# Interleaving the two edge-list sorts on the Vector engine and the Tensor engine, with a second pair of list buffers

A Trainium2 kernel in raw Bass, reviewed for correctness before it was run.

## The reference

~~~python
import numpy as np
import jax
import jax.numpy as jnp
def _softmax(x, axis=-1):
    return jax.nn.softmax(x, axis=axis)
def _gelu(x):
    return jax.nn.gelu(x, approximate=True)
def _silu(x):
    return jax.nn.silu(x)
def _sigmoid(x):
    return jax.nn.sigmoid(x)
def _layernorm(x, axis=-1, eps=1e-05):
    m = jnp.mean(x, axis=axis, keepdims=True)
    v = jnp.var(x, axis=axis, keepdims=True)
    return (x - m) / jnp.sqrt(v + eps)
def _scatter_add(tgt, idx, src, axis=0):
    return tgt.at[idx].add(src)
def _segment_sum(src, seg, n):
    return jax.ops.segment_sum(src, seg, n)
kernel_name = 'mk_gnn_preln_d4_gnn_r16_04ef42'
def setup_inputs(seed: int=0):
    np.random.seed(seed)
    _w = jnp.asarray
    def _rec_inputs():
        import jax
        import jax.numpy as jnp
        _gk = jax.random.key(seed)
        x = -0.0005121 + 1.001 * jax.random.normal(jax.random.fold_in(_gk, 1), (3125, 64), jnp.float32)
        src = jax.random.randint(jax.random.fold_in(_gk, 2), (100000,), 0, 3125, jnp.int32)
        dst = jax.random.randint(jax.random.fold_in(_gk, 3), (100000,), 0, 3125, jnp.int32)
        _o = jnp.argsort(dst, stable=True)
        src = src[_o]
        dst = dst[_o]
        edge_attr_64 = -8.16379e-05 + 0.999858 * jax.random.normal(jax.random.fold_in(_gk, 12), (100000, 64), jnp.float32)
        return (x, src, dst, edge_attr_64)
    x, src, dst, edge_attr_64 = _rec_inputs()
    def _L0_gnn_setup():
        import jax, jax.numpy as jnp
        import numpy as np
        N = 3125
        E = 50000
        DIN = 64
        DEMB = 64
        H = 4
        DH = DEMB // H
        DFFN = DIN
        SLOPE = 0.2
        key = jax.random.key(seed)
        ks = jax.random.split(key, 9)
        s = 0.05
        return {'node_attr': jax.random.normal(ks[0], (N, DIN), jnp.float32), 'edge_index': jax.random.randint(ks[1], (E, 2), 0, N, dtype=jnp.int32), 'Wl': jax.random.normal(ks[2], (DEMB, DIN), jnp.float32) * s, 'Wr': jax.random.normal(ks[3], (DEMB, DIN), jnp.float32) * s, 'att': jax.random.normal(ks[4], (1, H, DH), jnp.float32) * s, 'W1': jax.random.normal(ks[5], (DFFN, DEMB + DIN), jnp.float32) * s, 'b1': jnp.zeros((DFFN,), jnp.float32), 'W2': jax.random.normal(ks[6], (DEMB, DFFN), jnp.float32) * s, 'b2': jnp.zeros((DEMB,), jnp.float32)}
    _L0_gnn_all = _L0_gnn_setup()
    _L0_gnn_in = {k: v for k, v in _L0_gnn_all.items() if k in ('Wl', 'Wr', 'att', 'W1', 'b1', 'W2', 'b2')}
    del _L0_gnn_all
    def _L1_gnn_setup():
        import jax, jax.numpy as jnp
        import numpy as np
        N = 6250
        E = 100000
        D = 64
        key = jax.random.key(seed)
        ks = jax.random.split(key, 6)
        scale = 1.0 / np.sqrt(3 * D)
        return {'h_e': jax.random.normal(ks[0], (N, D), dtype=jnp.float32), 'h_r': jax.random.normal(ks[1], (E, D), dtype=jnp.float32), 'W1': jax.random.normal(ks[2], (3 * D, D), dtype=jnp.float32) * scale, 'b1': jnp.zeros((D,), dtype=jnp.float32), 'W2': jax.random.normal(ks[3], (3 * D, D), dtype=jnp.float32) * scale, 'b2': jnp.zeros((D,), dtype=jnp.float32), 'edge_index': jax.random.randint(ks[4], (2, E), 0, N, dtype=jnp.int64)}
    _L1_gnn_all = _L1_gnn_setup()
    _L1_gnn_in = {k: v for k, v in _L1_gnn_all.items() if k in ('W1', 'b1', 'W2', 'b2')}
    del _L1_gnn_all
    def _L2_gnn_setup():
        import jax, jax.numpy as jnp
        import numpy as np
        V = 6250
        E = 100000
        C_IN = 64
        C_OUT = 64
        key = jax.random.key(seed)
        k1, k2, k3, k4, k5 = jax.random.split(key, 5)
        features = jax.random.normal(k1, (V, C_IN), dtype=jnp.float32)
        src = jax.random.randint(k2, (E,), 0, V, dtype=jnp.int32)
        tgt = jnp.sort(jax.random.randint(k3, (E,), 0, V, dtype=jnp.int32))
        W = jax.random.normal(k4, (C_OUT, 2 * C_IN), dtype=jnp.float32) * (1.0 / np.sqrt(2 * C_IN))
        b = jax.random.normal(k5, (C_OUT,), dtype=jnp.float32) * 0.01
        return {'features': features, 'src': src, 'tgt': tgt, 'W': W, 'b': b}
    _L2_gnn_all = _L2_gnn_setup()
    _L2_gnn_in = {k: v for k, v in _L2_gnn_all.items() if k in ('W', 'b')}
    del _L2_gnn_all
    def _L3_gnn_setup():
        import jax, jax.numpy as jnp
        import numpy as np
        N, E, D, H = (3125, 31250, 64, 8)
        LN_EPS = 1e-05
        SM_EPS = 1e-16
        SLOPE = 0.2
        def layer_norm(x, g, b):
            mu = jnp.mean(x, axis=-1, keepdims=True)
            var = jnp.mean((x - mu) ** 2, axis=-1, keepdims=True)
            return (x - mu) * jax.lax.rsqrt(var + LN_EPS) * g + b
        key = jax.random.key(seed)
        ks = jax.random.split(key, 12)
        glorot = lambda k, shape: jax.random.normal(k, shape, jnp.float32) * np.sqrt(2.0 / (shape[0] + shape[-1]))
        return {'x': jax.random.normal(ks[0], (N, D), jnp.float32), 'edge_index': jax.random.randint(ks[1], (2, E), 0, N, jnp.int64), 'W_att': glorot(ks[2], (D, H * D)), 'att_src': glorot(ks[3], (H, D)), 'att_dst': glorot(ks[4], (H, D)), 'bias_att': jnp.zeros((D,), jnp.float32), 'W1': glorot(ks[5], (D, 2 * D)), 'b1': jnp.zeros((2 * D,), jnp.float32), 'W2': glorot(ks[6], (2 * D, D)), 'b2': jnp.zeros((D,), jnp.float32), 'ln1_g': jnp.ones((D,), jnp.float32), 'ln1_b': jnp.zeros((D,), jnp.float32), 'ln2_g': jnp.ones((D,), jnp.float32), 'ln2_b': jnp.zeros((D,), jnp.float32)}
    _L3_gnn_all = _L3_gnn_setup()
    _L3_gnn_in = {k: v for k, v in _L3_gnn_all.items() if k in ('W_att', 'att_src', 'att_dst', 'bias_att', 'W1', 'b1', 'W2', 'b2', 'ln1_g', 'ln1_b', 'ln2_g', 'ln2_b')}
    del _L3_gnn_all
    return {'x': x, 'src': src, 'dst': dst, 'edge_attr_64': edge_attr_64, 'L0_gnn_Wl': _L0_gnn_in['Wl'], 'L0_gnn_Wr': _L0_gnn_in['Wr'], 'L0_gnn_att': _L0_gnn_in['att'], 'L0_gnn_W1': _L0_gnn_in['W1'], 'L0_gnn_b1': _L0_gnn_in['b1'], 'L0_gnn_W2': _L0_gnn_in['W2'], 'L0_gnn_b2': _L0_gnn_in['b2'], 'L1_gnn_W1': _L1_gnn_in['W1'], 'L1_gnn_b1': _L1_gnn_in['b1'], 'L1_gnn_W2': _L1_gnn_in['W2'], 'L1_gnn_b2': _L1_gnn_in['b2'], 'L2_gnn_W': _L2_gnn_in['W'], 'L2_gnn_b': _L2_gnn_in['b'], 'L3_gnn_W_att': _L3_gnn_in['W_att'], 'L3_gnn_att_src': _L3_gnn_in['att_src'], 'L3_gnn_att_dst': _L3_gnn_in['att_dst'], 'L3_gnn_bias_att': _L3_gnn_in['bias_att'], 'L3_gnn_W1': _L3_gnn_in['W1'], 'L3_gnn_b1': _L3_gnn_in['b1'], 'L3_gnn_W2': _L3_gnn_in['W2'], 'L3_gnn_b2': _L3_gnn_in['b2'], 'L3_gnn_ln1_g': _L3_gnn_in['ln1_g'], 'L3_gnn_ln1_b': _L3_gnn_in['ln1_b'], 'L3_gnn_ln2_g': _L3_gnn_in['ln2_g'], 'L3_gnn_ln2_b': _L3_gnn_in['ln2_b']}
def reference(x, src, dst, edge_attr_64, L0_gnn_Wl, L0_gnn_Wr, L0_gnn_att, L0_gnn_W1, L0_gnn_b1, L0_gnn_W2, L0_gnn_b2, L1_gnn_W1, L1_gnn_b1, L1_gnn_W2, L1_gnn_b2, L2_gnn_W, L2_gnn_b, L3_gnn_W_att, L3_gnn_att_src, L3_gnn_att_dst, L3_gnn_bias_att, L3_gnn_W1, L3_gnn_b1, L3_gnn_W2, L3_gnn_b2, L3_gnn_ln1_g, L3_gnn_ln1_b, L3_gnn_ln2_g, L3_gnn_ln2_b):
    import jax
    import jax.numpy as jnp
    def _L0_gnn_ref(node_attr, edge_index, Wl, Wr, att, W1, b1, W2, b2):
        import jax, jax.numpy as jnp
        import numpy as np
        N = 3125
        E = 50000
        DIN = 64
        DEMB = 64
        H = 4
        DH = DEMB // H
        DFFN = DIN
        SLOPE = 0.2
        ngl = (node_attr @ Wl.T).reshape(N, H, DH)
        ngr = (node_attr @ Wr.T).reshape(N, H, DH)
        idx = jnp.concatenate([edge_index, edge_index[:, ::-1]], axis=0)
        src, dst = (idx[:, 0], idx[:, 1])
        gl = ngl[src]
        gr = ngr[dst]
        score = (att * jax.nn.leaky_relu(gl + gr, SLOPE)).sum(-1)
        m = jax.ops.segment_max(score, src, num_segments=N)
        ex = jnp.exp(score - m[src])
        denom = jax.ops.segment_sum(ex, src, num_segments=N)
        alpha = ex / (denom[src] + 1e-16)
        out = jax.ops.segment_sum(gr * alpha[:, :, None], src, num_segments=N)
        out = out.reshape(N, H * DH)
        h = jnp.concatenate([out, node_attr], axis=1)
        h = jax.nn.gelu(h @ W1.T + b1, approximate=False)
        return h @ W2.T + b2
    def _L1_gnn_ref(h_e, h_r, W1, b1, W2, b2, edge_index):
        import jax, jax.numpy as jnp
        import numpy as np
        N = 6250
        E = 100000
        D = 64
        src = edge_index[0]
        dst = edge_index[1]
        n = h_e.shape[0]
        deg = jax.ops.segment_sum(jnp.ones((src.shape[0],), h_e.dtype), dst, num_segments=n)
        inv_deg = (1.0 / jnp.maximum(deg, 1.0))[:, None]
        nbr_r = jax.ops.segment_sum(h_r, dst, num_segments=n) * inv_deg
        def layer(h, W, b):
            nbr_x = jax.ops.segment_sum(h[src], dst, num_segments=n) * inv_deg
            z = jnp.concatenate([h, nbr_x, nbr_r], axis=1)
            return jax.nn.relu(z @ W + b)
        h = layer(h_e, W1, b1)
        h = layer(h, W2, b2)
        return h
    def _L2_gnn_ref(features, src, tgt, W, b):
        import jax, jax.numpy as jnp
        import numpy as np
        V = 6250
        E = 100000
        C_IN = 64
        C_OUT = 64
        num_v = features.shape[0]
        local = features[tgt]
        nbr = features[src]
        x = jnp.concatenate([local, nbr - local], axis=-1)
        y = jnp.einsum('ec,oc->eo', x, W) + b
        s = jax.ops.segment_sum(y, tgt, num_segments=num_v)
        cnt = jax.ops.segment_sum(jnp.ones((y.shape[0],), y.dtype), tgt, num_segments=num_v)
        cnt = cnt[:, None]
        return jnp.where(cnt > 0, s / jnp.maximum(cnt, 1.0), 0.0)
    def _L3_gnn_ref(x, edge_index, W_att, att_src, att_dst, bias_att, W1, b1, W2, b2, ln1_g, ln1_b, ln2_g, ln2_b):
        import jax, jax.numpy as jnp
        import numpy as np
        N, E, D, H = (3125, 31250, 64, 8)
        LN_EPS = 1e-05
        SM_EPS = 1e-16
        SLOPE = 0.2
        def layer_norm(x, g, b):
            mu = jnp.mean(x, axis=-1, keepdims=True)
            var = jnp.mean((x - mu) ** 2, axis=-1, keepdims=True)
            return (x - mu) * jax.lax.rsqrt(var + LN_EPS) * g + b
        n = x.shape[0]
        h = (x @ W_att).reshape(n, H, D)
        a_src = jnp.einsum('nhc,hc->nh', h, att_src)
        a_dst = jnp.einsum('nhc,hc->nh', h, att_dst)
        loops = jnp.arange(n, dtype=edge_index.dtype)
        src = jnp.concatenate([edge_index[0], loops])
        dst = jnp.concatenate([edge_index[1], loops])
        e = a_src[src] + a_dst[dst]
        e = jnp.where(e > 0, e, SLOPE * e)
        m = jax.ops.segment_max(e, dst, num_segments=n)
        e = jnp.exp(e - m[dst])
        s = jax.ops.segment_sum(e, dst, num_segments=n)
        alpha = e / (s[dst] + SM_EPS)
        msg = alpha[:, :, None] * h[src]
        out = jax.ops.segment_sum(msg, dst, num_segments=n)
        att_out = out.mean(axis=1) + bias_att
        x1 = layer_norm(att_out + x, ln1_g, ln1_b)
        ff = jax.nn.relu(x1 @ W1 + b1) @ W2 + b2
        return layer_norm(ff + x1, ln2_g, ln2_b)
    edge_index = jnp.stack([src, dst])
    edge_index_t = jnp.stack([src, dst], axis=1)
    h = jnp.maximum(_layernorm(x, axis=-1), 0.0)
    x = x + _L0_gnn_ref(h, edge_index_t, L0_gnn_Wl, L0_gnn_Wr, L0_gnn_att, L0_gnn_W1, L0_gnn_b1, L0_gnn_W2, L0_gnn_b2)
    h = jnp.maximum(_layernorm(x, axis=-1), 0.0)
    x = x + _L1_gnn_ref(h, edge_attr_64, L1_gnn_W1, L1_gnn_b1, L1_gnn_W2, L1_gnn_b2, edge_index)
    h = jnp.maximum(_layernorm(x, axis=-1), 0.0)
    x = x + _L2_gnn_ref(h, src, dst, L2_gnn_W, L2_gnn_b)
    h = jnp.maximum(_layernorm(x, axis=-1), 0.0)
    x = x + _L3_gnn_ref(h, edge_index, L3_gnn_W_att, L3_gnn_att_src, L3_gnn_att_dst, L3_gnn_bias_att, L3_gnn_W1, L3_gnn_b1, L3_gnn_W2, L3_gnn_b2, L3_gnn_ln1_g, L3_gnn_ln1_b, L3_gnn_ln2_g, L3_gnn_ln2_b)
    return x
_drawn_inputs = setup_inputs
def setup_inputs(seed=0):
    import zlib
    import numpy as np
    out = dict(_drawn_inputs(seed))
    spreads = {'L0_gnn_b1': (0.0, 0.353),
     'L0_gnn_b2': (0.0, 0.1),
     'L1_gnn_b1': (0.0, 0.299),
     'L1_gnn_b2': (0.0, 0.1),
     'L3_gnn_bias_att': (0.0, 0.1),
     'L3_gnn_b1': (0.0, 0.1),
     'L3_gnn_b2': (0.0, 0.1),
     'L3_gnn_ln1_g': (1.0, 0.2),
     'L3_gnn_ln1_b': (0.0, 0.1),
     'L3_gnn_ln2_g': (1.0, 0.2),
     'L3_gnn_ln2_b': (0.0, 0.1)}
    factors = {'L0_gnn_Wl': 8.0,
     'L0_gnn_Wr': 4.015,
     'L0_gnn_att': 8.0,
     'L2_gnn_b': 6.508,
     'L3_gnn_att_src': 8.0,
     'L3_gnn_att_dst': 8.0}
    for name, (base, spread) in spreads.items():
        noise = np.random.default_rng([zlib.crc32(name.encode()), seed]).standard_normal(out[name].shape)
        drawn = base * np.exp(spread * noise) if base else spread * noise
        out[name] = jnp.asarray(drawn.astype(out[name].dtype))
    for name, factor in factors.items():
        out[name] = (out[name] * factor).astype(out[name].dtype)
    return out
~~~

## The kernel before

This version passed the check below.

Parts that the change does not touch are left out, as marked.

~~~python
import concourse.bass as bass
from concourse import mybir
from contextlib import ExitStack
import numpy as np
N, D, E = 3125, 64, 100000
P = 128
NC = -(-N // P)
NF = N // P
NR = N - NF * P
NP = NC * P
EP = P
EC = 784
EF = E // EP
EX = E - EF * EP
GT = 8
NG = E // (GT * P) + NC
NT = NG * GT
assert NG % 4 == 2 and NG <= P
assert EX == 32 and EC - GT < EF < EC and EC % (2 * GT) == 0 and EC % 28 == 0
NG0 = 2 * NG
NTS = NT + NC * GT
FULL = E // (GT * P)
SG = EC // (2 * GT)
SG1 = 6
EC1 = SG1 * 2 * GT
REC = 72
EPS, SLOPE = 1e-5, 0.2
VA = 4
LL = 10
SWL = 1 << LL
NGB = GT * P // P
KEYEND = (NC << 19) | 4095
RP, RB, RK = 216, 8, 4
RH = RB // 2
TB = RB * RK
NBL = RP // RB
NB0, NB3 = 2 * NBL, NBL
ROWS = P * RP
MW = 2 * TB + 3 * RB
W0, W3 = D + 2 * 4, 8 * D + 2 * 8
LOW = -1e29
assert RK * ROWS >= E + (RK - 1) * N and NBL * RB == RP and EC + NC * RK <= SWL
BIG = 1e30
H0, H3 = 4, 8
SW = 2048
BT = 16
NU = 272
TE = 2 * P
NTL = NU * 4
MT = 2 * NTL
NKB = -(-NTL // P)
LASTP = NTL - (NKB - 1) * P
CELLS = NC * NC
NOV = NTL - CELLS
OVB = 29
SLOTS = CELLS + OVB * BT
HB = 13
NBS = 2 * NC
OVG = OVB * BT // 4
RING = 9
PARTS = (slice(0, 16), slice(16, NC))
LEAD = 4
CORDER = [2 * c for c in range(LEAD)] + [2 * c + 1 for c in range(LEAD)] + list(range(2 * LEAD, NBS))
OVERS = [range(t, min(t + 2, OVB)) for t in range(0, OVB, 2)]
# ... lines 65 to 74 left out
ITEMS = list(turn_order())
DURING = 1 + max(k for k, (what, _) in enumerate(ITEMS) if what == "over")
ADVANCE, FORM = 37, 39
KP = 14
NCW = NC + NC % 2
ULR = (0, 4, 8, 12, 15, 19, 23, 27, 30, 34, 34)
LAST = NB0 - 10
FIRST = 16
SORTED_IN, SORT_FRONT = 8, 104
ENDS = (slice(0, 8), slice(8, 16), slice(16, NC))
UP3 = list(enumerate([(k * 512, k * 512 + 512) for k in range(4)] + [(2048 + k * 384, 2432 + k * 384) for k in range(3)]))
UNITS_AT, KEYS_AT = SORTED_IN + 6, SORTED_IN + 4
# ... lines 87 to 89 left out
def build(nc, t, out):
    F, I, U, BF = mybir.dt.float32, mybir.dt.int32, mybir.dt.uint32, mybir.dt.bfloat16
    ALU, ACT, AX = mybir.AluOpType, mybir.ActivationFunctionType, mybir.AxisListType.X
    ctx = ExitStack()
    with ctx:
        def sb(name, shape, dt=F):
            return ctx.enter_context(nc.sbuf_tensor(name, shape, dt))
        def pst(name, shape):
            return ctx.enter_context(nc.psum_tensor(name, shape, F))
        def sem(name):
            return ctx.enter_context(nc.semaphore(name))
        rec = nc.dram_tensor("rec_dram", (P * NTS + (EC - EF) * P, REC), F).ap()
        recv = rec[0:P * NTS, :].rearrange("(p t) f -> p t f", p=P)
        lin = nc.dram_tensor("lin_dram", (2, P * SWL), F).ap()
        meta = nc.dram_tensor("meta_dram", (P, NB0, MW), F).ap()
        own0 = nc.dram_tensor("own0_dram", (P * 2 * RP + 2 * NP, D), F).ap()
        own3 = nc.dram_tensor("own3_dram", (P * RP + NP, H3), F).ap()
        rows0 = nc.dram_tensor("rows0_dram", (P * 2 * RP + 2 * P + 1, W0), F).ap()
        rows3 = nc.dram_tensor("rows3_dram", (P * RP + P + 1, W3), F).ap()
        tab = [nc.dram_tensor(f"tab{k}_dram", (NP, w), F).ap() for k, w in ((0, D + H0), (1, D + H3))]
        tabl = nc.dram_tensor("tabl_dram", (NP, D), F).ap()
        tabd = nc.dram_tensor("tabd_dram", (NP, H3), F).ap()
        mt = nc.dram_tensor("mt_dram", (P, SLOTS, P), BF).ap()
        cells = nc.dram_tensor("cells_dram", (2, NTL), F).ap()
        keyd = nc.dram_tensor("keys_dram", (P * SWL,), F).ap()
# ... lines 115 to 174 left out
        OHX = sb("OHX", [P, 16384], BF)
        OHXf = OHX[:].bitcast(F)
        RG = arena2[:, 0:4 * GT * REC].rearrange("p (r t f) -> p r t f", r=4, t=GT)
# ... lines 178 to 186 left out
        dc = sb("dc", [P, 2, RB, H3])
        RUNS = sb("RUNS", [P, 2, H3 * RB])
        again_ = sb("again_", [P, H3 * RB])
        rden_ = sb("rden_", [P, 2, RB * H3])
        rst_u = sb("rst_u", [P, 3, NC], U)
        rend_u = sb("rend_u", [P, 3, NC], U)
        fidx = sb("fidx", [P, 3], U)
        nfi = sb("nfi", [P, 2], U)
        nfl = sb("nfl", [P, 2, 3])
        bnd = sb("bnd", [P, 2 * P])
        rmc = sb("rmc", [P, 2 * P])
        ps = sb("ps", [P, 2, D])
        ohf_ = oh[:].rearrange("p r t n -> p (r t n)")
        SBL = [ohf_[:, k * SWL:(k + 1) * SWL] for k in range(2)]
        KL = [ohf_[:, (2 + k) * SWL:(3 + k) * SWL] for k in range(2)]
        SB3 = [OHXf[:, k * SWL:(k + 1) * SWL] for k in range(2)]
        KI, KI2 = [OHXf[:, k * 1024:(k + 1) * 1024].bitcast(I) for k in range(2)]
        SD = OHXf[:, 2048:2048 + 2 * MT].bitcast(BF)
        mones = [u.bitcast(BF).rearrange("p (o t n) -> p o t n", o=2, n=P) for u in
                 (OHXf[:, 0:GT * P], OHXf[:, GT * P:2 * GT * P], OHXf[:, 6400:6400 + GT * P], ohf_[:, 3072:3072 + GT * P])]
        mst = ohf_.bitcast(BF)[:, 2 * SW:2 * SW + 4 * 512].rearrange("p (q f) -> p q f", q=4)
        roh = ohf_[:, 0:2 * GT * P].rearrange("p (q t n) -> p q t n", q=2, n=P)
        LB = arena2[:, 1312:1312 + 2 * RP * RK].rearrange("p (l x) -> p l x", l=2)
        MS = [OHXf[:, a:a + NBL * MW].rearrange("p (g x) -> p g x", x=MW) for a in (2048, 4520)]
        lcol = V3f[:, 2304:2304 + 8 * RP]
        ramp_i = OHXf[0:NC, 7200:7200 + NOV].bitcast(I)
        ramp = OHXf[0:NC, 7200:7200 + NOV]
        begin_of, id_of, place, cell14 = [arena2[:, 6532 + 12 * k:6532 + 12 * k + NKB] for k in range(4)]
        TK = OHXf[:, 4096:4096 + NKB * TE]
        cw = [OHXf[0:NC, 4400 + 32 * k:4432 + 32 * k] for k in range(12)]
        masks = [OHXf[0:NC, 5000 + 480 * k:5000 + 480 * k + NOV] for k in range(2)]
# ... lines 218 to 222 left out
        X = sb("X", [P, NC, D])
        Hn = sb("Hn", [P, NC, D])
        M = sb("M", [P, NC * H3])
        AS = sb("AS", [P, NC, 2 * H3])
# ... lines 227 to 234 left out
        GL = arena2[:, 3328:3328 + NC * D].rearrange("p (c d) -> p c d", d=D)
        LIN = M[:, 0:NC * H0].rearrange("p (c h) -> p c h", h=H0)
        GR = arena2[:, 3328 + NC * D:3328 + 2 * NC * D].rearrange("p (c d) -> p c d", d=D)
        TH = ohf_[0:D, 0:NC * P]
        NRT = OHXf[0:D, 0:2 * NC * D]
        NBW = [OHXf[:, k * NC * D:(k + 1) * NC * D].rearrange("p (c d) -> p c d", d=D) for k in (2, 3)]
        SUM3 = area(0, 3)
        CELL = area(3).rearrange("p (c d) -> p c d", d=D)
        CAT = area(4, 2).rearrange("p (c d) -> p c d", d=2 * D)
        T = area(6, 2)
        XC = arena2[:, 3328:3328 + NC * D].rearrange("p (c d) -> p c d", d=D)
        SQ = arena2[:, 3328 + NC * D:3328 + 2 * NC * D].rearrange("p (c d) -> p c d", d=D)
        T2 = area(4, 2)
        TT = [OHXf[:, q * 512:(q + 1) * 512] for q in range(2)]
        TB3 = arena[:, 0:NC * (D + H3)].rearrange("p (c d) -> p c d", d=D + H3)
        OUTN = XC
# ... lines 251 to 271 left out
        XB = nbr_r
# ... lines 273 to 280 left out
        ZF = arena[:, 12800:13312]
        HC = CAT[:, :, 0:D]
        wraw = OHXf[0:D, 0:7 * D]
        WT = sb("WT", [P, 5, D])
# ... lines 285 to 324 left out
        S = {x: sem("s_" + x) for x in names}
# ... lines 326 to 456 left out
        def _(sp):
            for l, name in enumerate(("dst", "src")):
                sp.dma_start(key_i[l][:, 0:EF], t[name][0:EF * EP].rearrange("(p j) -> p j", p=EP)).then_inc(S["keys"], 16)
                sp.dma_start(key_i[l][0:EX, EF:EF + 1], t[name][EF * EP:E].rearrange("(p o) -> p o", o=1)).then_inc(S["keys"], 16)
            sp.wait_ge(S["x"], 1)
            sp.dma_start(X[:, 0:NF, :], t["x"][0:NF * P, :].rearrange("(c p) d -> p c d", p=P)).then_inc(S["xin"], 16)
# ... lines 463 to 485 left out
            sp.dma_start(recv[:, FULL * GT:NT, :].rearrange("p (a b) f -> p a (b f)", b=GT),
                         blank[:].rearrange("p b f -> p (b f)").unsqueeze(1).to_broadcast([P, NG - FULL, GT * REC])).then_inc(S["fill"], 16)
            sp.wait_ge(S["lt"], 1)
            sp.wait_ge(S["fill"], 16)
            for c in range(0, NC, 5):
                ends = nc.values_load_multi_w_load_instructions(
                    ltab[0:1, c:c + 5], engines=[mybir.EngineType.SP], min_val=0, max_val=NG + NC - 1,
                    skip_runtime_bounds_check_because="the table holds group numbers")[1]
                for k in range(5):
                    sp.dma_start(recv[:, bass.ds(ends[k] * GT, GT), :], blank[:]).then_inc(S["fill"], 16)
            sp.wait_ge(S["zf"], 2)
            sp.dma_start(own0[0:P * 2 * RP, :].rearrange("(p a b) d -> p a (b d)", p=P, b=8), ZF.unsqueeze(1).to_broadcast([P, RP // 4, 512])).then_inc(S["filz"], 16)
# ... lines 498 to 509 left out
                sp.wait_ge(S["tsrc"], n)
                sp.dma_start(dst.rearrange("(c p) d -> p c d", p=P), src).then_inc(S["tb"], 16)
            table(1, GL, tabl)
            table(2, GR, tab[0][:, 0:D])
            table(2, LIN, tab[0][:, D:D + H0])
            sp.wait_ge(S["pre"], 3)
            for k, (first, rest) in enumerate(((cw[5][:, 0:NC], masks[0][0:1]), (cw[4][:, 0:NC], masks[1][0:1]))):
                sp.dma_start(cells[k, 0:CELLS].rearrange("(d j) -> d j", j=NC), first).then_inc(S["tbs"], 16)
                sp.dma_start(cells[k:k + 1, CELLS:NTL], rest).then_inc(S["tbs"], 16)
            sp.wait_ge(S["tbs"], 64)
            for k, dst in enumerate((begin_of, id_of)):
                sp.dma_start(dst[:, 0:NKB - 1], cells[k, 0:(NKB - 1) * P].rearrange("(k p) -> p k", p=P), allow_slow_non_contiguous=True).then_inc(S["tbs"], 16)
                sp.dma_start(dst[0:LASTP, NKB - 1:NKB], cells[k, (NKB - 1) * P:NTL].rearrange("(p o) -> p o", o=1)).then_inc(S["tbs"], 16)
            for l in range(2):
                sp.wait_ge(S["sorted"], l + 1)
                sp.dma_start(lin[l].rearrange("(p x) -> p x", p=P), SBL[l_at]).then_inc(S["lnd"], 16)
                sp.wait_ge(S["lnd"], 16 * (l + 1))
                sp.dma_start(LB[:, l, :], lin[l][0:P * RP * RK].rearrange("(p x) -> p x", p=P)).then_inc(S["lbi"], 16)
            for l in range(2):
                sp.wait_ge(S["met"], l + 1)
                sp.dma_start(meta[:, l * NBL:(l + 1) * NBL, :], MS[l]).then_inc(S["mtd"], 16)
            sp.dma_start(mt[:, NTL:SLOTS, :], ZF[:, 0:64 * (SLOTS - NTL)].bitcast(BF).rearrange("p (s n) -> p s n", n=P)).then_inc(S["ovz"], 16)
            sp.wait_ge(S["osc"], 2 * 16 * NC)
            sp.wait_ge(S["psg"], 2 * 16)
            for l in range(2):
                sp.dma_start(own0[0:P * 2 * RP, :].rearrange("(p l f) d -> p l f d", p=P, l=2)[:, l, 0, :], ps[:, l, :]).then_inc(S["psw"], 16)
            sp.wait_ge(S["psw"], 2 * 16)
            sp.wait_ge(S["mtd"], 2 * 16)
            def load_meta(hd, b):
                after(sp, S[hd.x + "ow"], b.g - 2)
                sp.dma_start(jsf[:, b.r, :], meta[:, bass.ds(b.g, 1), :].rearrange("p o x -> p (o x)")).then_inc(S[f"meta{b.r}"], 16)
# ... lines 541 to 572 left out
            def store_keys():
                sp.wait_ge(S["sorted"], 3)
                sp.dma_start(keyd.rearrange("(p x) -> p x", p=P), SB3[l_at]).then_inc(S["lnd"], 16)
            spans(sp, NB0, 3, serve0, SORTED_IN, store_keys, LAST // 4 - 1)
            for q in range(2):
# ... lines 578 to 584 left out
            for k in range(3 * len(ITEMS)):
                r, (what, at_) = k // len(ITEMS), ITEMS[k % len(ITEMS)]
                if k == RING - 3:
                    sp.wait_ge(S["lin"], 4)
                if k >= RING:
                    r0, (what0, at0) = (k - RING) // len(ITEMS), ITEMS[(k - RING) % len(ITEMS)]
# ... lines 591 to 625 left out
        def _(gp):
# ... lines 627 to 646 left out
            gp.wait_ge(S["blank"], 3)
            gp.wait_ge(S["fill"], 16 * (1 + NC))
            def hold(sem_, val, count):
                gp.wait_ge(S["pd"], count)
# ... lines 651 to 678 left out
            def gather_keys():
# ... lines 680 to 682 left out
                for k in range(NKB):
                    n = P if k < NKB - 1 else LASTP
                    gp.indirect_dma_start(TK[0:n, k * TE:(k + 1) * TE], None, windows, row_of(place[0:n, k:k + 1].bitcast(U))).then_inc(S["tkg"], 16)
            def gather(hd, n, table, taken):
                x = hd.x
                def rows(a):
# ... lines 689 to 751 left out
        def _(act):
            A = nc.scalar
# ... lines 754 to 903 left out
        def _(v):
            V = nc.vector
# ... lines 906 to 942 left out
            acc_n = acc[:, 0:NC * D].rearrange("p (c d) -> p c d", d=D)
            def empty(u, value):
                link(V.memset(u[0:EX, EF + 1:EC], value))
                link(V.memset(u[EX:2 * EX, EF:EC], value))
                link(V.memset(u[2 * EX:P, EF:EC], value))
            for l in range(2):
                empty(cols(l), 0.0)
            v.wait_ge(S["keys"], 64)
            for l in range(2):
                link(V.tensor_copy(idf[l], key_i[l]))
# ... lines 953 to 964 left out
            link(V.tensor_copy(tcol[:], tcol_i[:]))
            V.tensor_scalar(t128, ones[0:NC, 0:EP], tcol[:, 0:1], float(GT * P), ALU.mult, ALU.mult).then_inc(S["tcol"], 1)
            v.wait_ge(S["tot"], 2)
            ended, groups, unused, spare_ = [lrow[:, k * NC:(k + 1) * NC] for k in range(4)]
# ... lines 969 to 999 left out
            norm(Hn[:], X[:])
            V.memset(vdum[:, 0:1], 0.0).then_inc(S["ev"], 1)
            link(V.tensor_tensor(off[:], off[:], cnt1[:], ALU.add))
            places(EC1, EC)
# ... lines 1004 to 1007 left out
            V.tensor_scalar(rowidx[:, EF + 2:EF + 3], pidx_i[:, 7:8], float(P * (NTS + 2)), None, ALU.add).then_inc(S["rows"], 1)
            v.wait_ge(S["lin"], 1)
            V.tensor_copy(GL, acc_n).then_inc(S["tsrc"], 1)
            v.wait_ge(S["tsrc"], 1)
            V.memset(vdum[:, 0:1], 0.0).then_inc(S["ev"], 1)
            def paired(o):
                return o.rearrange("p t (n e) -> p t n e", e=2)
# ... lines 1015 to 1020 left out
            def degree_ones(i, q):
                after(v, S["dgm"], i * 2 + q - 1)
                part = [0]
                def ones_of(o, values, wide, a, n):
                    k = bass.ds((i * 2 + q) * KP + a, n)
                    V.tensor_tensor(paired(o[:, a:a + n]), iota_pairs(n, wide, EP),
                                    values[:, k, :].unsqueeze(2).to_broadcast([EP, n, wide // 2, 2]), ALU.is_equal).then_inc(S["dg"], 1)
                    part[0] += 1
                    v.wait_ge(S["dg"], i * 12 + q * 6 + part[0])
# ... lines 1030 to 1042 left out
            link(V.tensor_copy(ramp, ramp_i))
            v.wait_ge(S["lin"], 2)
            v.wait_ge(S["wts"], 16 * 29)
            link(V.tensor_copy(GR, acc_n))
            link(V.tensor_tensor(nbr_r[:], GR, attb[:].unsqueeze(1).to_broadcast([P, NC, D]), ALU.mult))
            link(V.tensor_reduce(LIN, nbr_r[:].rearrange("p c (h e) -> p c h e", h=H0), AX, ALU.add))
            V.tensor_scalar(LIN, LIN, SLOPE, None, ALU.mult).then_inc(S["tsrc"], 1)
            v.wait_ge(S["dgm"], EC // KP)
            degf, rowf, needf, cumf = [lcol[:, k * 50:(k + 1) * 50] for k in range(4)]
            rowi = lcol[:, 200:250].bitcast(I)
# ... lines 1053 to 1073 left out
            def elsewhere(val, spare):
                link(V.tensor_tensor(spare, spare, val, ALU.subtract))
                link(V.tensor_tensor(spare, spare, empty_[:, 0:val.shape[-1]], ALU.mult))
                link(V.tensor_tensor(spare, spare, val, ALU.add))
            def row_index(dst, val, unused0, unused3, each):
                link(V.tensor_scalar(spare, nid, each, unused3, ALU.mult, ALU.add))
                elsewhere(val[:, 0:NC], spare[:, 0:NC])
# ... lines 1081 to 1142 left out
            def overflow_tables():
# ... lines 1144 to 1151 left out
                link(V.tensor_scalar(jtab[:], jtab[:], NC - 1, None, ALU.min))
                V.memset(vdum[:, 2:3], 0.0).then_inc(S["pre"], 1)
            for k in range(2):
                link(V.tensor_tensor(attsd[:, k, :], attsd[:, k, :], watt, ALU.mult))
# ... lines 1156 to 1185 left out
            def turn_over(bufs, m=None):
                V.memset(vdum[:, 0:1], 0.0).then_inc(S["srt"], 1)
                dst = bufs[1 - at[0]]
                for q in range(dst.shape[-1] // 512):
# ... lines 1190 to 1200 left out
            def ordered(bufs, stages):
                for what, b, c in stages:
                    if what == "turn":
                        turn_over(bufs, b)
                    elif what == "sign":
                        signed(bufs, b)
                    else:
                        compare(bufs, b, c)
            def part(u, gone, bit, val):
                if bit < gone:
                    return u.rearrange("p (a b y d) -> p a b y d", y=2, b=1 << (gone - bit - 1), d=1 << bit)[:, :, :, val, :]
                return u.rearrange("p (a y b d) -> p a y b d", y=2, b=1 << (bit - gone - 1), d=1 << gone)[:, :, val, :, :]
            def part_of_all(u, bit, val, other, val_o):
                high, low = max(bit, other), min(bit, other)
                x, y = (val, val_o) if bit > other else (val_o, val)
                return u.rearrange("p (a x b y d) -> p a x b y d", x=2, b=1 << (high - low - 1), y=2, d=1 << low)[:, :, x, :, y, :]
            def half_of_all(u, bit, val):
                return u.rearrange("p (g k d) -> p g k d", k=2, d=1 << bit)[:, :, val, :]
            def list_ordered():
                keys, whole, turned_ = SBL[0], SBL[1], acc[:, 0:SWL]
                lows, highs = [keys[:, 0:512], keys[:, 512:1024]], [acc[:, 1024:1536], acc[:, 1536:2048]]
                side = [0]
                def stage(low, high, bit, following):
                    beside_sort()
                    side[0] = 1 - side[0]
                    to = lows[side[0]], highs[side[0]]
                    for op, o in ((ALU.min, 0), (ALU.max, 1)):
                        for w in range(2):
                            second = part_of_all(turned_, bit, 1, following, w) if high is None else part(high, bit, following, w)
                            V.tensor_tensor(part(to[w], following, bit, o), part(low, bit, following, w), second, op).then_inc(S["v"], 1)
                            n[0] += 1
                    v.wait_ge(S["v"], n[0])
                    return to
                def stage_out(low, high, bit):
                    beside_sort()
                    second = half_of_all(turned_, bit, 1) if high is None else high.rearrange("p (g d) -> p g d", d=1 << bit)
                    for op, o in ((ALU.min, 0), (ALU.max, 1)):
                        V.tensor_tensor(half_of_all(whole, bit, o), low.rearrange("p (g d) -> p g d", d=1 << bit), second, op).then_inc(S["v"], 1)
                        n[0] += 1
                    v.wait_ge(S["v"], n[0])
                def turn_in(bit):
                    V.memset(vdum[:, 0:1], 0.0).then_inc(S["srt"], 1)
                    banks[0] += 2
                    v.wait_ge(S["stp"], banks[0])
                    turned[0] += 1
                    side[0] = 1 - side[0]
                    low = lows[side[0]]
                    link(V.tensor_copy(low.rearrange("p (g d) -> p g d", d=1 << bit), half_of_all(turned_, bit, 0)))
                    for b in range(bit, 0, -1):
                        low, high = stage(low, None if b == bit else high, b, b - 1)
                    stage_out(low, None if bit == 0 else high, 0)
                low, high = whole[:, 0:512], highs[0]
                for x, to in enumerate((low, high)):
                    for w in range(2):
                        link(V.tensor_scalar(part(to, 0, 1, w), part_of_all(keys, 0, x, 1, w), 1.0 - 2 * w, None, ALU.mult))
                for k in range(1, LL):
                    for b in range(k - 1, 0, -1):
                        low, high = stage(low, high, b, b - 1)
                    low, high = stage(low, high, 0, k)
                    if k < LL - 1:
                        for u, val in ((low, 1), (high, 0)):
                            o = part(u, k, k + 1, val)
                            link(V.tensor_scalar(o, o, -1.0, None, ALU.mult))
                    else:
                        link(V.tensor_scalar(low, low, sgn[:, 0:1], None, ALU.mult))
                        link(V.tensor_scalar(high, high, sgn[:, 0:1], -1.0, ALU.mult, ALU.mult))
                for b in range(LL - 1, 0, -1):
                    low, high = stage(low, high, b, b - 1)
                stage_out(low, high, 0)
                link(V.tensor_scalar(whole, whole, sgn2[:, 0:1], None, ALU.mult))
                for m in range(1, 8):
                    turn_in(m - 1)
                    turn_in(LL - 1)
                    if m < 7:
                        link(V.tensor_scalar(whole, whole, sgn2[:, m:m + 1], None, ALU.mult))
            for l in range(2):
                if l:
                    v.wait_ge(S["lnd"], 16)
                link(V.memset(SBL[0], float(KEYEND)))
                link(V.scalar_tensor_tensor(SBL[0][0:EP, 0:EC], idf[l], 4096.0, idf[1 - l], ALU.mult, ALU.add))
                empty(SBL[0], float(KEYEND))
                fill = SBL[0][:, EC:EC + NC * RK].rearrange("p (c m) -> p c m", m=RK)
                link(V.tensor_tensor(fill, needf[:, l * NC:(l + 1) * NC].unsqueeze(2).to_broadcast([P, NC, RK]),
                                     iota[:, 0:RK].unsqueeze(1).to_broadcast([P, NC, RK]), ALU.is_gt))
                link(V.tensor_tensor(fill, fill, kn.unsqueeze(2).to_broadcast([P, NC, RK]), ALU.mult))
                link(V.tensor_scalar(fill, fill, float(KEYEND), None, ALU.add))
                list_ordered()
                V.memset(vdum[:, 0:1], 0.0).then_inc(S["srt"], 1)
                V.memset(vdum[:, 1:2], 0.0).then_inc(S["sorted"], 1)
            node, again, whole_, first_ = [lcol[:, 400 + RP * k:400 + RP * (k + 1)] for k in range(4)]
            for l in range(2):
                v.wait_ge(S["lbi"], 16 * (l + 1))
                ki, oth = [KL[k][:, 0:RP * RK] for k in range(2)]
                lb = LB[:, l, :]
                mp = MS[l]
                link(V.tensor_copy(ki.bitcast(I), lb))
                link(V.tensor_scalar(oth.bitcast(I), ki.bitcast(I), 4095, None, ALU.bitwise_and))
                link(V.tensor_copy(oth, oth.bitcast(I)))
                link(V.tensor_scalar(lb, oth, 4095.0, None, ALU.is_equal))
                by = lambda b: b.rearrange("p (g x) -> p g x", x=TB)
                link(V.scalar_tensor_tensor(mp[:, :, 0:TB].bitcast(U), by(lb), -4095.0, by(oth), ALU.mult, ALU.add))
                link(V.tensor_scalar(mp[:, :, TB:2 * TB], by(lb), -BIG, None, ALU.mult))
                link(V.tensor_scalar(ki.bitcast(I), ki.bitcast(I), 12, None, ALU.logical_shift_right))
                link(V.tensor_copy(node, ki.bitcast(I).rearrange("p (f k) -> p f k", k=RK)[:, :, 0]))
# ... lines 1305 to 1309 left out
                link(V.tensor_scalar(mp[:, :, 2 * TB + 2 * RB:MW], again.rearrange("p (g f) -> p g f", f=RB), -1.0, BIG, ALU.add, ALU.mult))
                V.memset(vdum[:, 2:3], 0.0).then_inc(S["met"], 1)
                nv = nfl[:, l, :]
                link(V.tensor_copy(nv[:, 0:1], node[:, 0:1]))
# ... lines 1314 to 1327 left out
            for l in range(2):
                for k in range(3):
                    o = KL[0][:, (l * 3 + k) * P:(l * 3 + k + 1) * P]
                    link(V.tensor_scalar(o, ones[:], nfl[:, l, k:k + 1], None, ALU.mult))
            V.memset(vdum[:, 0:1], 0.0).then_inc(S["mlb"], 1)
            v.wait_ge(S["mlm"], 1)
            first3, last3 = [accw[:, k * 2 * P:(k + 1) * 2 * P].rearrange("p (l n) -> p l n", l=2) for k in range(2)]
# ... lines 1335 to 1349 left out
            empty(SB3[0], float(NC << 19))
            V.memset(vdum[:, 1:2], 0.0).then_inc(S["cb"], 1)
            v.wait_ge(S["cb"], 1)
            at[0] = 0
# ... lines 1354 to 1358 left out
            def sort_more(a):
# ... lines 1360 to 1362 left out
                if a.g == SORTED_IN - 1:
                    assert at[0] == l_at
                    V.memset(vdum[:, 1:2], 0.0).then_inc(S["sorted"], 1)
            def units_ready():
                v.wait_ge(S["tkg"], NKB * 16)
# ... lines 1368 to 1372 left out
                for part in range(3):
# ... lines 1374 to 1377 left out
                    else:
                        turned_, wide = pw[:, 0:2 * LASTP].rearrange("p (e s) -> p e s", e=2), 2 * LASTP
                        ordered_ = KI[:, 0:wide].rearrange("p (s e) -> p e s", e=2)
                    V.tensor_copy(ordered_, turned_).then_inc(S["sub"], 1)
                    v.wait_ge(S["sub"], 2 * part + 3)
                    for o, val, op in ((0, 127, ALU.bitwise_and), (1, 7, ALU.logical_shift_right)):
# ... lines 1384 to 1393 left out
            link(V.memset(DX0, 0.0))
            V.memset(vdum[:, 1:2], 0.0).then_inc(S["cb"], 1)
            def scores(hd, a, st, summed):
                x, H, OW, SO = hd.x, hd.H, hd.OW, hd.SO
# ... lines 1398 to 1432 left out
                V.tensor_tensor(ew[:, a.q, 0:TB * H].rearrange("p (f k h) -> p f k h", k=RK, h=H), sc[:, 0:TB * H].rearrange("p (f k h) -> p f k h", k=RK, h=H),
                                hd.runs(a.q).unsqueeze(2).to_broadcast([P, RB, RK, H]), ALU.subtract).then_inc(S[x + "e"], 1)
            def matrix_ones(c):
                after(v, S["mmm"], c.u - 3)
# ... lines 1437 to 1510 left out
            def exponential(x, k):
                V.memset(vdum[:, 3:4], 0.0).then_inc(S[x + "cx"], 1)
                v.wait_ge(S[x + "cb"], k)
            def carried(mt_, vals, resets, Xm, d, b, X_, lists):
# ... lines 1515 to 1524 left out
            link(V.tensor_copy(MR0.rearrange("p l (h e) -> p l h e", h=H0), TL0[:, :, D + H0:].unsqueeze(3).to_broadcast([P, 2, H0, D // H0 + 1])))
            V.memset(vdum[:, 3:4], 0.0).then_inc(S["act"], 1)
            v.wait_ge(S["acp"], 1)
            w0 = D + H0
# ... lines 1529 to 1536 left out
            link(V.tensor_tensor(CM[:, 1:256], CM[:, 1:256], Xm[:, 0:255], ALU.add))
            V.memset(vdum[:, 3:4], 0.0).then_inc(S["act"], 1)
            v.wait_ge(S["acp"], 2)
            v.wait_ge(S["afg"], 2 * 16)
            Cv = pt[:, 0:2 * w0].rearrange("p (l x) -> p l x", l=2)
            CMv = pt[:, 256:256 + 2 * w0].rearrange("p (l h e) -> p l h e", l=2, h=H0)[:, :, :, 0]
            FM = F0[:, :, w0:]
# ... lines 1544 to 1555 left out
            def bias_of(k):
                return bias[:, k, :].unsqueeze(1).to_broadcast([P, NC, D])
            v.wait_ge(S["lin"], 3)
            V.tensor_tensor(NBW[0], acc_n, bias_of(1), ALU.add).then_inc(S["act"], 1)
            v.wait_ge(S["act"], 3)
            link(V.tensor_tensor(X[:], X[:], bias_of(0), ALU.add))
            v.wait_ge(S["lin"], 4)
            link(V.tensor_tensor(NBW[1], acc_n, bias_of(2), ALU.add))
            link(V.tensor_copy(CAT[:, :, D:2 * D], Hn[:]))
            EM = E0[:, :, :, w0:]
# ... lines 1566 to 1779 left out
            carried(pt[0:H3, 512:512 + P], None, rmc[0:H3, 0:P], Ym, dy, by_, Y_, 1)
            V.memset(vdum[:, 3:4], 0.0).then_inc(S["dcx"], 4)
            states3(final, sums, 1)
            link(V.tensor_tensor(CMY[:, 1:P], CMY[:, 1:P], Ym[:, 0:P - 1], ALU.add))
# ... lines 1784 to 1786 left out
            assert st_.k == 22 and sums.k == 24 and carry.k == 24
            V.memset(vdum[:, 0:1], 0.0).then_inc(S["dct"], 1)
            v.wait_ge(S["dcp"], 2)
            v.wait_ge(S["dcb"], 4)
# ... lines 1791 to 1795 left out
            link(V.tensor_tensor(CTY[:, 1:P], Y_[:, 0:P - 1], bnd[0:H3, 1:P], ALU.mult))
            V.memset(vdum[:, 3:4], 0.0).then_inc(S["dct"], 1)
            v.wait_ge(S["dcp"], 3)
            v.wait_ge(S["dfg"], 16)
            Cv, Cd, CMv = pt[:, 0:512], pt[:, 512:520], pt[:, 520:528]
            FM = F3[:, 520:528]
# ... lines 1802 to 1816 left out
            def weights_begun(k):
# ... lines 1818 to 1821 left out
                link(V.tensor_tensor(FX3[:, 1, cs], Mv[:, cs], Mx[:, cs], ALU.subtract))
                V.memset(vdum[:, 3:4], 0.0).then_inc(S["dcx"], 1)
            def weights_done(k):
                cs = ENDS[k]
# ... lines 1826 to 1860 left out
            for cs in halves:
# ... lines 1862 to 1866 left out
                gained(Hn[:, cs, :], 1, 2, cs)
                V.memset(vdum[:, 0:1] if cs.start == 0 else vdum[:, 1:2], 0.0).then_inc(S["ev"], 1)
            for k, cs in enumerate(halves):
                n_ = cs.stop - cs.start
                link(V.tensor_tensor(XC[:, cs], Hn[:, cs, :], bias[:, 4, :].unsqueeze(1).to_broadcast([P, n_, D]), ALU.add))
                v.wait_ge(S["lin"], 14 + k + 1)
                link(V.tensor_tensor(Hn[:, cs, :], XC[:, cs], acc_n[:, cs], ALU.add))
                centred(Hn[:, cs, :], cs)
# ... lines 1875 to 1879 left out
        def _(pe):
# ... lines 1881 to 1898 left out
            def product(parts, width, chunks=range(NC), at_=0):
                pe.wait_ge(S["tc"], ntp[0])
                for c in chunks:
                    o = acc[:, at_ + c * width:at_ + (c + 1) * width]
                    for n, (TL, K, R) in enumerate(parts):
                        last = nc.tensor.matmul(o, TL[0:K, c * P:(c + 1) * P], R, start=n == 0, stop=n == len(parts) - 1)
                last.then_inc(S["lin"], 1)
            def hidden(W, part):
                pe.wait_ge(S["tc"], ntp[0])
# ... lines 1908 to 1920 left out
            pe.wait_ge(S["const"], 5)
            nc.tensor.matmul(pu[0:NC, 0:1], cnt[:], ones[0:EP, 0:1], start=True, stop=True).then_inc(S["tot"], 1)
            pe.wait_ge(S["tcol"], 1)
            nc.tensor.matmul(pu[0:NC, 8:9], triinc[0:NC, 0:NC], tcol[:], start=True, stop=True)
            nc.tensor.matmul(pu[0:1, 16:16 + NC], tcol[:], triinc[0:NC, 0:NC], start=True, stop=True)
            nc.tensor.matmul(pu[0:1, 256:256 + NC], tcol[:], ident[0:NC, 0:NC], start=True, stop=True)
            nc.tensor.matmul(pu[0:EP, 64:64 + NC], tri[0:EP, 0:EP], cnt[:], start=True, stop=False)
            nc.tensor.matmul(pu[0:EP, 64:64 + NC], t128, tri[0:NC, 0:NC], start=False, stop=True).then_inc(S["tot"], 1)
            pe.wait_ge(S["tcol"], 2)
            nc.tensor.matmul(accw[0:1, 0:NG], ones[0:NC, 0:1], gmat, start=True, stop=True).then_inc(S["tot"], 1)
# ... lines 1931 to 1947 left out
            nc.tensor.matmul(acc[:, 0:50], triinc[:], lcol[:, 50:100], start=True, stop=True)
            nc.tensor.matmul(acc[:, 50:100], ones[:], lcol[:, 50:100], start=True, stop=True).then_inc(S["rpm"], 1)
            def chunk_of(g):
                return nc.values_load(ctab[0:1, bass.ds(g, 1)], engines=[mybir.EngineType.PE], min_val=0, max_val=NC - 1,
                                      skip_runtime_bounds_check_because="the table is capped at the last chunk")
            pe.wait_ge(S["pre"], 1)
            nc.tensor.matmul(acc[0:NC, 1024:1026], tri[0:NC, 0:NC], cw[10][:, 0:2], start=True, stop=True).then_inc(S["pre"], 1)
            for j in range(NC + 1):
                pe.wait_ge(S["ovk"], j + 1)
                nc.tensor.matmul(accw[0:1, 0:NOV], cw[8][:, j:j + 1], masks[j % 2], start=j == 0, stop=j == NC)
                nc.tensor.matmul(pt[0:1, 512:512 + NOV], cw[9][:, j:j + 1], masks[j % 2], start=j == 0, stop=j == NC).then_inc(S["ovm"], 1)
            turns = [0]
            def turn_blocks(into, src, count):
                for b in range(count):
                    last = nc.tensor.transpose(into[:, b * P:(b + 1) * P], src[:, b * P:(b + 1) * P], ident[:])
                    if b % 4 == 3:
                        last.then_inc(S["stp"], 1)
            side = [0]
            def sort_turns(into, bufs, stages):
                for what, _, _ in stages:
                    if what == "turn":
                        turns[0] += 1
                        pe.wait_ge(S["srt"], turns[0])
                        turn_blocks(into, bufs[side[0]], SWL // P)
                    if what != "sign":
                        side[0] = 1 - side[0]
            for l in range(2):
                for _ in range(14):
                    turns[0] += 1
                    pe.wait_ge(S["srt"], turns[0])
                    turn_blocks(acc, SBL[1], SWL // P)
                turns[0] += 1
                pe.wait_ge(S["srt"], turns[0])
            pe.wait_ge(S["mlb"], 1)
            for k, o in enumerate((accw[:, 0:P], accw[:, 2 * P:3 * P], pu[:, 0:P], accw[:, P:2 * P], accw[:, 3 * P:4 * P], pu[:, P:2 * P])):
                last = nc.tensor.matmul(o, KL[0][:, k * P:(k + 1) * P], ident[:], start=True, stop=True)
            last.then_inc(S["mlm"], 1)
            side[0] = 0
            sort_turns(pw, SB3, edge_sort[0:SORT_FRONT])
            for k in range(4):
                nc.tensor.matmul(acc[:, k * 512:(k + 1) * 512], zrow[0:1, 0:P], zrow[0:1, :], start=True, stop=True, skip_group_check=True)
            def units_turned():
                pe.wait_ge(S["sub"], 1)
                for part in range(3):
                    if part:
                        pe.wait_ge(S["sub"], 2 * part + 1)
                    n = P if part < 2 else LASTP
                    for b in range(8 if part < 2 else 2):
# ... lines 1996 to 2109 left out
            for j in range(4):
                nc.tensor.transpose(acc[:, j * P:(j + 1) * P], TL3[:, j * P:(j + 1) * P], ident[:])
            nc.tensor.transpose(acc[0:H3, 512:512 + P], TL3[:, 512:520], ident[:]).then_inc(S["dcp"], 1)
            pe.wait_ge(S["dct"], 3)
            for j in range(4):
# ... lines 2115 to 2148 left out
_INS = ['x', 'src', 'dst', 'edge_attr_64', 'L0_gnn_Wl', 'L0_gnn_Wr', 'L0_gnn_att', 'L0_gnn_W1', 'L0_gnn_b1', 'L0_gnn_W2', 'L0_gnn_b2',
# ... lines 2150 to 2152 left out
def kernel(**inputs):
# ... lines 2154 to 2159 left out
    for name in _INS:
        a = _np.ascontiguousarray(inputs[name])
        arrays[f"in_{name}_dram"] = a
        args[name] = nc.dram_tensor(f"in_{name}_dram", a.shape, _mybir.dt.from_np(a.dtype), kind="ExternalInput").ap()
    out = nc.dram_tensor("out_0_dram", (N, D), _mybir.dt.float32, kind="ExternalOutput").ap()
# ... lines 2165 to 2168 left out
~~~

## The change

The two list sorts, by destination and by source, used to run one after the other, and the Vector engine waited at every transpose. Each sort becomes a generator that yields while its list is transposed, so one list is merged while the Tensor engine turns the other. The second list moves into `KL`. A new `taken()` signal tells the Tensor engine that the shared transpose banks have been read and may be refilled.

~~~diff
--- before.py
+++ after.py
@@ -198,8 +198,9 @@
         ps = sb("ps", [P, 2, D])
         ohf_ = oh[:].rearrange("p r t n -> p (r t n)")
         SBL = [ohf_[:, k * SWL:(k + 1) * SWL] for k in range(2)]
         KL = [ohf_[:, (2 + k) * SWL:(3 + k) * SWL] for k in range(2)]
+        LISTS = [SBL, KL]
         SB3 = [OHXf[:, k * SWL:(k + 1) * SWL] for k in range(2)]
         KI, KI2 = [OHXf[:, k * 1024:(k + 1) * 1024].bitcast(I) for k in range(2)]
         SD = OHXf[:, 2048:2048 + 2 * MT].bitcast(BF)
         mones = [u.bitcast(BF).rearrange("p (o t n) -> p o t n", o=2, n=P) for u in
@@ -521,9 +522,9 @@
                 sp.dma_start(dst[:, 0:NKB - 1], cells[k, 0:(NKB - 1) * P].rearrange("(k p) -> p k", p=P), allow_slow_non_contiguous=True).then_inc(S["tbs"], 16)
                 sp.dma_start(dst[0:LASTP, NKB - 1:NKB], cells[k, (NKB - 1) * P:NTL].rearrange("(p o) -> p o", o=1)).then_inc(S["tbs"], 16)
             for l in range(2):
                 sp.wait_ge(S["sorted"], l + 1)
-                sp.dma_start(lin[l].rearrange("(p x) -> p x", p=P), SBL[l_at]).then_inc(S["lnd"], 16)
+                sp.dma_start(lin[l].rearrange("(p x) -> p x", p=P), LISTS[l][l_at]).then_inc(S["lnd"], 16)
                 sp.wait_ge(S["lnd"], 16 * (l + 1))
                 sp.dma_start(LB[:, l, :], lin[l][0:P * RP * RK].rearrange("(p x) -> p x", p=P)).then_inc(S["lbi"], 16)
             for l in range(2):
                 sp.wait_ge(S["met"], l + 1)
@@ -1215,10 +1216,10 @@
                 x, y = (val, val_o) if bit > other else (val_o, val)
                 return u.rearrange("p (a x b y d) -> p a x b y d", x=2, b=1 << (high - low - 1), y=2, d=1 << low)[:, :, x, :, y, :]
             def half_of_all(u, bit, val):
                 return u.rearrange("p (g k d) -> p g k d", k=2, d=1 << bit)[:, :, val, :]
-            def list_ordered():
-                keys, whole, turned_ = SBL[0], SBL[1], acc[:, 0:SWL]
+            def list_ordered(l):
+                (keys, whole), turned_ = LISTS[l], acc[:, 0:SWL]
                 lows, highs = [keys[:, 0:512], keys[:, 512:1024]], [acc[:, 1024:1536], acc[:, 1536:2048]]
                 side = [0]
                 def stage(low, high, bit, following):
                     beside_sort()
@@ -1237,19 +1238,26 @@
                     for op, o in ((ALU.min, 0), (ALU.max, 1)):
                         V.tensor_tensor(half_of_all(whole, bit, o), low.rearrange("p (g d) -> p g d", d=1 << bit), second, op).then_inc(S["v"], 1)
                         n[0] += 1
                     v.wait_ge(S["v"], n[0])
+                def taken():
+                    V.memset(vdum[:, 0:1], 0.0).then_inc(S["srt"], 1)
                 def turn_in(bit):
                     V.memset(vdum[:, 0:1], 0.0).then_inc(S["srt"], 1)
+                    yield
                     banks[0] += 2
                     v.wait_ge(S["stp"], banks[0])
                     turned[0] += 1
                     side[0] = 1 - side[0]
                     low = lows[side[0]]
                     link(V.tensor_copy(low.rearrange("p (g d) -> p g d", d=1 << bit), half_of_all(turned_, bit, 0)))
                     for b in range(bit, 0, -1):
                         low, high = stage(low, None if b == bit else high, b, b - 1)
+                        if b == bit:
+                            taken()
                     stage_out(low, None if bit == 0 else high, 0)
+                    if bit == 0:
+                        taken()
                 low, high = whole[:, 0:512], highs[0]
                 for x, to in enumerate((low, high)):
                     for w in range(2):
                         link(V.tensor_scalar(part(to, 0, 1, w), part_of_all(keys, 0, x, 1, w), 1.0 - 2 * w, None, ALU.mult))
@@ -1268,26 +1276,33 @@
                     low, high = stage(low, high, b, b - 1)
                 stage_out(low, high, 0)
                 link(V.tensor_scalar(whole, whole, sgn2[:, 0:1], None, ALU.mult))
                 for m in range(1, 8):
-                    turn_in(m - 1)
-                    turn_in(LL - 1)
+                    yield from turn_in(m - 1)
+                    yield from turn_in(LL - 1)
                     if m < 7:
                         link(V.tensor_scalar(whole, whole, sgn2[:, m:m + 1], None, ALU.mult))
-            for l in range(2):
-                if l:
-                    v.wait_ge(S["lnd"], 16)
-                link(V.memset(SBL[0], float(KEYEND)))
-                link(V.scalar_tensor_tensor(SBL[0][0:EP, 0:EC], idf[l], 4096.0, idf[1 - l], ALU.mult, ALU.add))
-                empty(SBL[0], float(KEYEND))
-                fill = SBL[0][:, EC:EC + NC * RK].rearrange("p (c m) -> p c m", m=RK)
+            def list_filled(l):
+                keys = LISTS[l][0]
+                link(V.memset(keys, float(KEYEND)))
+                link(V.scalar_tensor_tensor(keys[0:EP, 0:EC], idf[l], 4096.0, idf[1 - l], ALU.mult, ALU.add))
+                empty(keys, float(KEYEND))
+                fill = keys[:, EC:EC + NC * RK].rearrange("p (c m) -> p c m", m=RK)
                 link(V.tensor_tensor(fill, needf[:, l * NC:(l + 1) * NC].unsqueeze(2).to_broadcast([P, NC, RK]),
                                      iota[:, 0:RK].unsqueeze(1).to_broadcast([P, NC, RK]), ALU.is_gt))
                 link(V.tensor_tensor(fill, fill, kn.unsqueeze(2).to_broadcast([P, NC, RK]), ALU.mult))
                 link(V.tensor_scalar(fill, fill, float(KEYEND), None, ALU.add))
-                list_ordered()
-                V.memset(vdum[:, 0:1], 0.0).then_inc(S["srt"], 1)
-                V.memset(vdum[:, 1:2], 0.0).then_inc(S["sorted"], 1)
+            def list_sorted(l):
+                list_filled(l)
+                yield from list_ordered(l)
+                V.memset(vdum[:, 1:2] if l == 0 else vdum[:, 2:3], 0.0).then_inc(S["sorted"], 1)
+                yield
+            sorting = [list_sorted(l) for l in range(2)]
+            for _ in range(15):
+                for each in sorting:
+                    next(each)
+            V.memset(vdum[:, 0:1], 0.0).then_inc(S["srt"], 1)
+            v.wait_ge(S["lnd"], 32)
             node, again, whole_, first_ = [lcol[:, 400 + RP * k:400 + RP * (k + 1)] for k in range(4)]
             for l in range(2):
                 v.wait_ge(S["lbi"], 16 * (l + 1))
                 ki, oth = [KL[k][:, 0:RP * RK] for k in range(2)]
@@ -1970,15 +1985,13 @@
                         pe.wait_ge(S["srt"], turns[0])
                         turn_blocks(into, bufs[side[0]], SWL // P)
                     if what != "sign":
                         side[0] = 1 - side[0]
-            for l in range(2):
-                for _ in range(14):
-                    turns[0] += 1
-                    pe.wait_ge(S["srt"], turns[0])
-                    turn_blocks(acc, SBL[1], SWL // P)
-                turns[0] += 1
-                pe.wait_ge(S["srt"], turns[0])
+            for k in range(28):
+                pe.wait_ge(S["srt"], 1 if k == 0 else 2 * k + 1)
+                turn_blocks(acc, LISTS[k % 2][1], SWL // P)
+            turns[0] = 57
+            pe.wait_ge(S["srt"], turns[0])
             pe.wait_ge(S["mlb"], 1)
             for k, o in enumerate((accw[:, 0:P], accw[:, 2 * P:3 * P], pu[:, 0:P], accw[:, P:2 * P], accw[:, 3 * P:4 * P], pu[:, P:2 * P])):
                 last = nc.tensor.matmul(o, KL[0][:, k * P:(k + 1) * P], ident[:], start=True, stop=True)
             last.then_inc(S["mlm"], 1)
~~~

## The check

The check is the build for the chip, then a run in the instruction-level simulator with its race detector on. The run must end, and the outputs must be finite and agree with the reference within bounds. The ways it can end:

A. it passes
B. a data race: two accesses to the same memory (SBUF, PSUM or DRAM) that nothing orders, a PSUM bank conflict among them
C. a semaphore race: a wait that different increments can meet, or an increment or clear that is not ordered with a wait and can change what the wait sees
D. deadlock or hang: instructions wait on each other for ever, whether the build finds the cycle, the simulator stops, or the run times out
E. NaN or inf turns up in an output or on the way
F. wrong values: finite, but they differ from the reference by more than the check allows
G. a read of memory that was never written or still holds another tile's data, or an access out of bounds
H. the build refuses the kernel: no space, an operand or instruction that the hardware rules do not allow, or a check of the builder such as low-precision accumulation
I. the chip stops the program with an error

## The review, before the run

**Handshake counts.** In the first round the Vector engine raises `srt` to 1 (list 0 asks) and 2 (list 1 asks). Each resume, except the last of each list, then adds one `taken()` and one request: 3 and 4 for list 0, 5 and 6 for list 1, and so on.
- Turn k waits for 2k+1. Turn 1 at 3 has list 1's request (2) and list 0's taken (3). Turn 2 at 5 has list 0's second request (4) and list 1's taken (5).
- The total is 28 requests + 28 takens + 1 final = 57, which is `turns[0] = 57`. The edge sort continues at 58.
- `stp` gains 2 per turn, and the shared `banks[0]` asks for 2, 4, 6 in the same alternation. It ends at 56 as before.
- Each generator yields 14 times at turns and once at the end, so 15 rounds match. No cycle of waits found.

**PSUM.**
- `turned_` is `acc[:, 0:1024]`, banks 0 and 1. `highs` is `acc[:, 1024:2048]`, banks 2 and 3. The Tensor engine fills the first pair while the Vector engine works in the second, so there is no bank collision.
- `turned_` is last read in the stage with `b == bit`, or in `stage_out` for bit 0. Both end in `v.wait_ge(S["v"], n[0])` before `taken()`.
- `highs` is shared by the two lists, but no `high` lives across a `yield`; each list is whole in `LISTS[l][1]` there.

**SBUF lists.**
- The wait on `stp` shows that a list's transposes have finished before `stage_out` overwrites `whole`.
- `KL` overlaps `TH`, whose reads end by `v.wait_ge(S["lin"], 2)`. `mst` and `mones[3]` share `KL`'s range and appear to belong to the later matrix phase.
- `ki, oth` overwrite `KL` after `v.wait_ge(S["lnd"], 32)`, so the store of list 1 has landed.
- `lin[l]` reads `LISTS[l][l_at]`, consistent with `whole` if `l_at` is 1, as the old code implies.
- Part of `beside_sort` is not shown. Its call count is unchanged, and list 0's first 54 stages still precede any turn.

**Least trusted: the dummy column `vdum[:, 0:1]`.** Both `taken()` and the request in `turn_in` are `V.memset(vdum[:, 0:1], 0.0).then_inc(S["srt"], 1)`. In the old sort each such write was followed by a wait on `stp` (or, at the end of list 0, on `lnd`, and at the end of list 1, on `lbi`). That proved it complete before the next write of the column.

That round trip is gone. With m = 1, `turn_in(0)` ends in `stage_out`, then `taken()`. The generator returns, and `turn_in(LL - 1)` opens with its own memset of the same column. These two writes are back to back, with no wait between them, in both lists.

In other pairs (request 1 and request 2, taken 7 and request 8) only `S["v"]` waits stand between, and these are on later instructions. The Trainium skill (VectorE: DVE Perf Modes) says that issue order and the drain do not make a same-engine dependence safe without a semaphore. A detector that asks for completion of the first write would report write after write.

The kernel itself suggests that this matters. It picks `vdum[:, 0:1] if cs.start == 0 else vdum[:, 1:2]` for two `ev` signals. It uses columns 0 and 1 for the old adjacent `srt` and `sorted` memsets. The change separates `sorted` into columns 1 and 2, but not `taken()` from the request. The data is a harmless zero, so only the detector would object. If it exempts in-order writes of one engine, the rest looks sound.

**Numerics.** Keys, compare order, signs and the final layout are unchanged, so values should match.

Chances: A 37, B 50, C 3, D 3, E 1, F 3, G 1, H 1, I 1.

Forecast: B

## The result

The version failed with a data race.

~~~text
RaceCondition: Single-core race (core 0)
WRITE(vdum) without proper synchronization with prior op WRITE(vdum) which is DVE instruction #1240, but this WRITE is only synchronized with DVE instructions through #1239.
Prior Instruction I-10535 : DVE Memset wait:S[s_v]>=834 out=[dt.float32@vdum_set:[[4, 1], [1, 1]]] mode=Const constant=0  update:S[s_srt]++1
Current Instruction I-10536 : DVE Memset out=[dt.float32@vdum_set:[[4, 1], [1, 1]]] mode=Const constant=0  update:S[s_srt]++1
~~~

## The repair

A later version passed the same check. Against the failing version:

~~~diff
--- before.py
+++ after.py
@@ -1234,19 +1234,19 @@
                     return to
                 def stage_out(low, high, bit):
                     beside_sort()
                     second = half_of_all(turned_, bit, 1) if high is None else high.rearrange("p (g d) -> p g d", d=1 << bit)
                     for op, o in ((ALU.min, 0), (ALU.max, 1)):
                         V.tensor_tensor(half_of_all(whole, bit, o), low.rearrange("p (g d) -> p g d", d=1 << bit), second, op).then_inc(S["v"], 1)
                         n[0] += 1
                     v.wait_ge(S["v"], n[0])
                 def taken():
-                    V.memset(vdum[:, 0:1], 0.0).then_inc(S["srt"], 1)
+                    V.memset(vdum[:, 3:4], 0.0).then_inc(S["srt"], 1)
                 def turn_in(bit):
                     V.memset(vdum[:, 0:1], 0.0).then_inc(S["srt"], 1)
                     yield
                     banks[0] += 2
                     v.wait_ge(S["stp"], banks[0])
                     turned[0] += 1
                     side[0] = 1 - side[0]
                     low = lows[side[0]]
                     link(V.tensor_copy(low.rearrange("p (g d) -> p g d", d=1 << bit), half_of_all(turned_, bit, 0)))
~~~

## Why

The fault is two writes of one dummy column with nothing between them. In the failing version both signals to the Tensor engine are the same statement, `V.memset(vdum[:, 0:1], 0.0).then_inc(S["srt"], 1)`. One stands in `taken()`, the other opens `turn_in`.

Most of the time the two are kept apart. For `bit` of 1 or more, `taken()` runs after the stage with `b == bit`. The rest of `turn_in` then runs at least `stage_out`, which ends in `v.wait_ge(S["v"], n[0])`. That wait is for a Vector instruction issued after the `taken()` memset, so by the detector's prefix rule ("synchronized with DVE instructions through #1239") it covers the memset too.

For `bit == 0` the order differs. In the round with m = 1 the code runs `yield from turn_in(m - 1)`, that is `turn_in(0)`:

1. `stage_out` issues its `min` and `max` operations and then `v.wait_ge(S["v"], n[0])`.
2. `if bit == 0: taken()` issues the first memset of column 0. The wait sits on it, which the message shows as `wait:S[s_v]>=834`. It is DVE instruction #1240.
3. `turn_in(0)` returns, and `turn_in(LL - 1)` opens with its own memset of column 0, before its `yield`. This instruction shows no wait.

The wait of step 1 proves the `max` operation complete, which is #1239. Nothing proves #1240 complete. The message says exactly this: the second write "is only synchronized with DVE instructions through #1239". Both printed instructions have the same output `vdum_set:[[4, 1], [1, 1]]` and both raise `s_srt`.

Only m = 1 produces this adjacency, once in each list. List 0 is resumed first, so its pair comes first in the Vector engine's order. That the report names list 0's pair is an inference, because the full count of `S["v"]` depends on lines left out.

The old sort had one memset per turn, followed at once by the wait on `S["stp"]`. The Tensor engine raises `stp` only after seeing `srt`, so each write was known complete before the next. The added `taken()` signal broke that pattern.

The repair changes one line: `taken()` writes `vdum[:, 3:4]`. The two adjacent writes now touch different bytes, so there is no conflict to order. Successive requests still share column 0 and successive `taken()` signals share column 3. Other Vector work with waits lies between any two of those, and the repaired run passed.

Nothing else in the change was touched. The buffers in `LISTS`, the thresholds `2 * k + 1`, the value 57 and the wait on `lnd` for 32 all passed as they stood.

The repair removes the race as defined, since the shared location is gone. It adds no ordering and none was needed for the handshake. Both memsets follow the wait of `stage_out` in program order, so the shared banks have been read before either of them signals. A wait on the first memset's completion before the second would also order the pair (not run).

## On a chip

No harm is to be expected: both instructions store 0.0 to the same dummy column from the same engine, so either order leaves the same bytes, and both signals come after the wait that closes `stage_out`. This rests on the code alone; neither version was shown running on a chip.

## The review in hindsight

The forecast was B and the cause named was the one reported. The deciding step was: "With m = 1, `turn_in(0)` ends in `stage_out`, then `taken()`. The generator returns, and `turn_in(LL - 1)` opens with its own memset of the same column." It follows the code across the boundary of two calls, where the two memsets run back to back although the call to `taken()` is the last line of `turn_in` and the request is its first.

Two points were weaker. The review left open the pairs with "only `S["v"]` waits" between them, "on later instructions". The repaired version still writes column 0 at every request and passes, so for the requests such waits are enough for this detector. The review also stretched the Trainium skill page: what is measured there is a same-engine read after write, not two writes, so the page does not show this pair to be unsafe on silicon. Its own remark that "only the detector would object" is the better statement.

## What to carry to other kernels

When a signal is carried by a Vector engine write to a dummy location, treat that location as a buffer: each new write needs proof that the last one has completed, or its own column. When a change adds a second signal beside an existing one, look for the trip in which the work between them shrinks to nothing, such as the smallest bit or an empty inner loop, and follow it across the return of one call into the start of the next. A wait placed before the first write says nothing about that write.
